# A change to a kernel

A Trainium2 kernel in raw Bass for eight cores. Each change is traced through the code before it is run; then its result is given, and at the end why.

## The inputs

From the reference program:

~~~python
kernel_name = 'mk_macaron_d2_jaxref_r8_d034b1'
~~~

The reference program's inputs, by name, type and shape, before any split over the cores:

~~~text
L0_attn_x: float32 [8, 256, 128]
L0_attn_Wqkv: float32 [384, 128]
L0_attn_Wproj: float32 [128, 128]
L0_attn_bproj: float32 [128]
L0_ffn_norm_g: float32 [128]
L0_ffn_norm_b: float32 [128]
L0_ffn_slot_g: float32 [128]
L0_ffn_slot_b: float32 [128]
L0_ffn_scale: float32 [1]
L0_ffn_slot_embeds: float32 [16, 64, 128]
L0_ffn_Wg: float32 [16, 128, 256]
L0_ffn_bg: float32 [16, 256]
L0_ffn_Wu: float32 [16, 128, 256]
L0_ffn_bu: float32 [16, 256]
L0_ffn_Wd: float32 [16, 256, 128]
L0_ffn_bd: float32 [16, 128]
L1_attn_Wq: float32 [128, 128]
L1_attn_Wk: float32 [128, 128]
L1_attn_Wv: float32 [128, 128]
L1_attn_Wo: float32 [128, 128]
L1_attn_bo: float32 [128]
L1_attn_proj: float32 [16, 32, 8]
L1_ffn_w1_w: float32 [512, 128]
L1_ffn_w1_s: float32 [512]
L1_ffn_w2_w: float32 [512, 128]
L1_ffn_w2_s: float32 [512]
L1_ffn_h1_w: float32 [512, 512]
L1_ffn_h1_s: float32 [512]
L1_ffn_h2_w: float32 [512, 512]
L1_ffn_h2_s: float32 [512]
L1_ffn_w3_w: float32 [128, 512]
L1_ffn_w3_s: float32 [128]
~~~

## The kernel

This version passes the check below. Parts that the changes do not touch are left out, as marked.

~~~python
from contextlib import ExitStack
import concourse.bass as bass
import concourse.mybir as mybir
import numpy as np
ALU = mybir.AluOpType
ACT = mybir.ActivationFunctionType
F32 = mybir.dt.float32
F32R = mybir.dt.float32r
BF16 = mybir.dt.bfloat16
I32 = mybir.dt.int32
U16 = mybir.dt.uint16
AX_X = mybir.AxisListType.X
AX_XY = mybir.AxisListType.XY
P = 128
CORES, SEQ, D = 8, 256, 128
PER = SEQ // P
EXPERTS, SLOTS, FE = 16, 64, 256
NSLOT = EXPERTS * SLOTS
ST = NSLOT // P
BANKS_L = ST // 2
UP_BIAS, UP = 4 * FE, 6 * FE
DOWN_BIAS, DOWN = 4 * D, 5 * D
UP_LOADS = ((0, 4), (4, 6), (6, 8))
DOWN_LOADS = ((0, 4), (4, 8))
LOADS = (("up", 0), ("up", 1), ("up", 2), ("down", 0), ("down", 1))
HEADS, HD = 16, 8
FEAT = 32
HF = HEADS * FEAT
FG = HF // P
HG = HEADS // FG
QK_BANKS = ((0, 6), (1, 3))
NORM_BANK = (3, 0)
KEY_ORDER = (1, 0)
PHI_BANK = ((0, 1), (4, 5))
VA = HG * HD + HG
HID = 512
HK = HID // P
# ... lines 38 to 57 stand in the diff
LN_TOTALS = dict(moments=2 * PER, var=PER, rstd=PER, z=PER, zturned=PER)
# ... lines 59 to 65 stand in the diff
TOTALS = {"m1": MOE_TOTALS, "f1": FFN_TOTALS}
EARLY = {}
LATE = {}
def columns(table, parts):
    at = 0
    for name, width in parts:
        table[name] = slice(at, at + width)
        at += width
    return at
# ... lines 75 to 79 left out
def build(nc, ins, out):
    with ExitStack() as ctx:
        def sb(name, shape, dtype=F32, scope=ctx):
            return scope.enter_context(nc.sbuf_tensor(name, shape, dtype))
        sems = {}
        def sem(name):
            stage, _, what = name.partition("_")
            if stage in ("m0", "m1", "f0", "f1") and what != "x":
                name = f"{stage[0]}_{what}"
            if name not in sems:
                sems[name] = ctx.enter_context(nc.semaphore(name))
            return sems[name]
# ... lines 92 to 94 left out
        def reached(name, value):
            return sem(name), value + earlier(name)
# ... lines 97 to 107 left out
        ident_r = sb("ident_r", [P, P], F32R)
# ... lines 109 to 111 left out
        z = {st: sb(f"z_{st}", [P, PER, D]) for st in STAGES}
        bn = {st: sb(f"bn_{st}", [P, PER, 6]) for st in STAGES}
        mom = {st: sb(f"mom_{st}", [P, PER, 2]) for st in STAGES}
        var = {st: sb(f"var_{st}", [P, PER]) for st in STAGES}
        rstd = {st: sb(f"rstd_{st}", [P, PER]) for st in STAGES}
        x_bias = sb("x_bias", [P, 2, PER, D])
        w3_half = sb("w3_half", [P, D])
        den_rows = sb("den_rows", [1, P + D + HEADS])
        qk_feat = sb("qk_feat", [P, 2, HF])
# ... lines 121 to 127 stand in the diff
        slot_col = sb("slot_col", [P, 2])
        slot_stat = sb("slot_stat", [P, ST, 8])
        slot_r = sb("slot_r", [P, 2, ST])
        moe = ExitStack()
# ... lines 132 to 138 stand in the diff
        negmax_s = sb("negmax_s", [P, ST], F32, moe)
        zsum_s = sb("zsum_s", [P, ST], F32, moe)
        rz_s = sb("rz_s", [P, ST], F32, moe)
# ... lines 142 to 150 stand in the diff
        la = ExitStack()
        la_zt = sb("la_zt", [P, SEQ], F32, la)
        la_v = sb("la_v", [P, PER, D + 2], F32, la)
        la_exp = sb("la_exp", [P, 2, SEQ], F32, la)
        la_min = sb("la_min", [P, 2, SEQ], F32, la)
        la_feat = sb("la_feat", [P, 2, SEQ], F32, la)
        la_kv = sb("la_kv", [P, D + HEADS], F32, la)
        la_den = sb("la_den", [P, PER, HEADS], F32, la)
# ... lines 159 to 176 left out
        sb("mixture_tiles", [P, MIXTURE_TILES], F32, beyond)
        experts = ExitStack()
        w_up = sb("w_up", [P, ST, UP], F32, experts)
        w_down = sb("w_down", [P, ST, DOWN], F32, experts)
# ... lines 181 to 187 left out
        act_lo = sb("act_lo", [P, 2, HK, SEQ], F32R, ffn)
        ffn.close()
        beyond.close()
        ps = ctx.enter_context(nc.psum_tensor("ps", [P, 8, 512], F32))
        block = ctx.enter_context(nc.Block())
        def half(i):
            return slice(i * P, i * P + P)
        def lt(name):
# ... lines 196 to 201 stand in the diff
            return [h * SH + j for j in range(SH) if ROWS_BY[h][j] == engine]
        @block.sync
        def _(sp):
            for h in range(2):
                sp.dma_start(slot_rows[:, h * SH:h * SH + SH, :].rearrange("p t d -> p (t d)"), ins["slot_embeds"][h])\
                    .then_inc(sem(f"ld_slots{h}"), 16)
            sp.dma_start(norm_rows[:], ins["norm_rows"]).then_inc(sem("ld_rows"), 16)
            for part, n in LOADS:
                dst, (a, b) = (w_up, UP_LOADS[n]) if part == "up" else (w_down, DOWN_LOADS[n])
# ... lines 211 to 218 left out
        def _(pool):
# ... lines 220 to 223 left out
            def affine_rows(st):
                gain, bias = (norm_rows[:, k * D:k * D + D].unsqueeze(1).broadcast_to([P, PER, D]) for k in range(2))
                if st == "m0":
# ... lines 227 to 229 left out
                pool.tensor_tensor(z_gained[:], z[st][:], gain, ALU.mult).then_inc(sem(f"{st}_affine"), 1)
                pool.wait_ge(*reached(f"{st}_affine", 1))
                pool.tensor_tensor(z_full[:], z_gained[:], bias, ALU.add).then_inc(sem(f"{st}_z_full"), 1)
            def with_bias(st, k, name):
# ... lines 234 to 236 left out
                pool.tensor_tensor(x_bias[:, k], x[:], lt(name).unsqueeze(1).broadcast_to([P, PER, D]), ALU.add)\
# ... lines 238 to 243 left out
            def slot_deviation(h):
                pool.wait_ge(sem("slot_var"), h + 1)
                cut = slice(h * SH, h * SH + SH)
                pool.tensor_tensor(slot_r[:, 1, cut], slot_r[:, 0, cut], half_power[:, 0:SH], ALU.pow).then_inc(sem("slot_rstd"), 1)
            def slot_norms(h):
                pool.wait_ge(sem("slot_shift"), h + 1)
                for t in rows_of(h, "P"):
                    pool.tensor_scalar(slot_rows[:, t, :], slot_rows[:, t, :], slot_r[:, 1, t:t + 1], slot_stat[:, t, 0:1], ALU.mult, ALU.add)\
# ... lines 252 to 254 left out
            pool.tensor_tensor(rstd["m0"][:], var["m0"][:], half_power[:, 0:PER], ALU.pow).then_inc(sem("m0_rstd"), PER)
            slot_norms(0)
            slot_deviation(1)
            affine_rows("m0")
            pool.wait_ge(sem("ld_late"), 16)
            pool.dma_start(ffw_hi[:], ins["ffw"][:, 0:H2]).then_inc(sem("ffw_hi"), 16)
# ... lines 261 to 263 left out
            reciprocal_deviation("m1")
            affine_rows("m1")
# ... lines 266 to 270 left out
            rows = fa_phi[:, 0, :].rearrange("p (h m) -> p h m", m=FEAT)
            pool.tensor_tensor(rows, rows, fa_shift[:, 0, :].unsqueeze(2).broadcast_to([P, HEADS, FEAT]), ALU.subtract).then_inc(sem("fa_subP"), 1)
            reciprocal_deviation("f1")
        @block.tensor
        def _(pe):
            def turn(dst, src):
                return pe.transpose(dst, src, ident)
            def keep_clock(bank, n):
                for _ in range(n):
                    pe.matmul(ps[:, bank, :], zeros[:, 0:P], zeros[:], start=True, stop=True, skip_group_check=True)
            def turn_tokens(st, banks):
                for i in range(PER):
                    pe.wait_ge(*reached(f"{st}_z", i + 1))
                    turn(ps[:, banks[i], 0:P], z[st][:, i, :])\
                        .then_inc(sem(f"{st}_zturned"), 1)
            def turn_slot_rows(h):
                for j in range(SH):
                    who = ROWS_BY[h][j]
                    pe.wait_ge(sem(f"slot_norm{who}{h}"), ROWS_BY[h][:j + 1].count(who))
                    mm = turn(ps[:, SLOT_BANK[h][j // 2], half(j % 2)], slot_rows[:, h * SH + j, :])
                    if j % 2:
                        mm.then_inc(sem("slot_turned"), 1)
            def moe_tensor(st):
                if st == "m0":
# ... lines 295 to 299 left out
                    keep_clock(0, WARM["rows"])
# ... lines 301 to 308 left out
                for k in range(BANKS_L):
                    if st == "m0":
# ... lines 311 to 314 left out
                    if st == "m1" and k == 3:
                        pe.wait_ge(sem("qk_feat"), 2)
                    for h in range(2):
                        t = 2 * k + h
                        mm = pe.matmul(ps[:, k, h * SEQ:h * SEQ + SEQ], slot_t[:, half(t)], zt[:],
                                       start=h == 0, stop=False, skip_group_check=True)
                    mm.then_inc(sem(f"{st}_logits"), 1)
                def dispatch_ready(k):
                    pe.wait_ge(*reached(f"{st}_disp_b" if k < 2 else f"{st}_disp_a", k % 2 + 1))
                def turn_dispatch(k):
# ... lines 325 to 327 left out
                    for i in range(PER):
                        for h in range(2):
                            mm = turn(ps[:, DISP_BANK[k], i * SEQ + h * P:i * SEQ + h * P + P], disp_t[:, 2 * k + h, half(i)])
                    mm.then_inc(sem(f"{st}_disp_turned"), 1)
                def slots(k):
# ... lines 333 to 335 left out
                    if k >= 2:
                        pe.wait_ge(*reached(f"{st}_slots_t", k - 1))
                    for i in range(PER):
                        mm = pe.matmul(ps[:, SUM_BANK[k], 0:2 * P], z_full[:, i, :], disp[:, k, i, :], start=i == 0, stop=i == PER - 1)
                    mm.then_inc(sem(f"{st}_slots"), 1)
                turn_dispatch(0)
                turn_dispatch(1)
                turn_dispatch(2)
                slots(0)
                turn_dispatch(3)
                slots(1)
                slots(2)
                pe.wait_ge(*reached(f"{st}_max_part", PER))
                for i in range(PER):
# ... lines 350 to 391 stand in the diff
                    for f in range(2):
# ... lines 393 to 440 stand in the diff
                pe.wait_ge(sem("ld_late"), 16)
                wqkv = lt("wqkv")
                for i in range(PER):
                    pe.wait_ge(sem(f"{st}_zt"), i + 1)
                    pe.matmul(ps[:, 2 + i, 0:D], la_zt[:, half(i)], wqkv[:, D:2 * D], start=True, stop=True).then_inc(sem(f"{st}_keys"), 1)
                pe.matmul(ps[:, 1, 0:SEQ], wqkv[:, 0:D], la_zt[:], start=True, stop=True).then_inc(sem(f"{st}_queries"), 1)
                for i in range(PER):
                    mm = pe.matmul(ps[:, 7, half(i)], la_zt[:, half(i)], wqkv[:, 2 * D:3 * D], start=True, stop=True)
                mm.then_inc(sem(f"{st}_values"), 1)
                pe.wait_ge(sem("den_rows"), 3)
                for i in range(PER):
                    pe.matmul(ps[:, 4 + i, 0:D + HEADS], den_rows[:, 0:P], den_rows[:, P:], start=True, stop=False, skip_group_check=True)
                pe.wait_ge(sem(f"{st}_v"), 1)
                pe.wait_ge(sem("la_ones"), 1)
                for i in range(PER):
                    pe.wait_ge(sem(f"{st}_kfeat"), i + 1)
                    mm = pe.matmul(ps[:, 6, 0:D + 1], la_feat[:, 0, half(i)], la_v[:, i, 0:D + 1], start=i == 0, stop=i == PER - 1)
                mm.then_inc(sem(f"{st}_kv_sums"), 1)
# ... lines 459 to 461 left out
                for i in range(PER):
                    pe.matmul(ps[:, 4 + i, 0:D + HEADS], la_feat[:, 1, half(i)], la_kv[:], start=False, stop=True, skip_group_check=True)\
                        .then_inc(sem(f"{st}_sums"), 1)
                keep_clock(0, WARM["la_sums"])
                for i in range(PER):
                    pe.wait_ge(sem(f"{st}_o"), i + 1)
                    turn(ps[:, 2 + i, 0:P], la_o[:, i, :]).then_inc(sem(f"{st}_oturned"), 1)
                for i in range(PER):
                    pe.wait_ge(sem(f"{st}_ot"), i + 1)
                    pe.matmul(ps[:, 7 * i, 0:D], la_ot[:, half(i)], lt("wproj"), start=True, stop=True).then_inc(sem(f"{st}_projected"), 1)
                for k, bank in QK_BANKS:
                    pe.matmul(ps[:, bank, :], lt("wqk_rows")[:, k * D:k * D + D], lt("proj_bd"), start=True, stop=True).then_inc(sem("qk_feat_ps"), 1)
                keep_clock(1, WARM[st])
            def ffn_tensor(st):
                def network(exact):
# ... lines 477 to 480 left out
                    for o in range(HK):
                        for bank, block in ((o, o), (4 + o, HK + o)):
                            pe.matmul(ps[:, bank, 0:SEQ], w[:, half(block)], view(fz_hi[:]), start=True, stop=False, skip_group_check=True)
                        pe.wait_ge(*reached(f"{st}_zlo", PER))
                        for bank, block, name in ((o, o, "gate"), (4 + o, HK + o, "up")):
                            pe.matmul(ps[:, bank, 0:SEQ], w[:, half(block)], view(fz_lo[:]), start=False, stop=True, skip_group_check=True)\
                                .then_inc(sem(f"{st}_{name}"), 1)
                    for layer in range(2):
                        def product(k, part, o):
                            at = (W12, H1)[layer] + k * HID + o * P
                            return pe.matmul(ps[:, 4 * layer + o, 0:SEQ], w[:, at:at + P], view(part[:, layer, k, :]),
                                             start=k == 0 and part is act_hi, stop=k == HK - 1 and part is act_lo, skip_group_check=True)
# ... lines 493 to 514 left out
                for k in range(HK):
                    pe.wait_ge(*reached(f"{st}_whole2", k + 1))
                    for i in range(PER):
                        mm = pe.matmul(ps[:, i, 0:D], act_whole[:, 2, k, half(i)], ffw[:, H2 + k * D:H2 + k * D + D], start=k == 0, stop=k == HK - 1)
                        if k == HK - 1:
                            mm.then_inc(sem(f"{st}_last"), 1)
                if st != "f1":
                    keep_clock(2, WARM[st])
            def favor_tensor(st):
# ... lines 524 to 526 left out
                def features(a):
                    pe.matmul(ps[:, 4 + a, :], fa_zt[:, half(a % 2)], qk_feat[:, a // 2, :], start=True, stop=True).then_inc(sem(f"{st}_xw"), 1)
                def norms(k):
                    pe.wait_ge(sem(f"{st}_sq"), k + 1)
                    for i in range(PER):
                        for r in range(2):
                            at = i * P + r * 64
                            mm = pe.matmul(ps[r * 64:r * 64 + 64, NORM_BANK[k], i * HEADS:i * HEADS + HEADS], fa_sq[:, k, at:at + 64],
                                           lt("headcols"), start=True, stop=True)
                    mm.then_inc(sem(f"{st}_norms"), 1)
# ... lines 537 to 545 left out
                for i in range(PER):
                    mm = pe.matmul(ps[:, 1, half(i)], fa_zt[:, half(i)], fw[:, 2 * D:3 * D], start=True, stop=True)
                mm.then_inc(sem(f"{st}_vrows"), 1)
# ... lines 549 to 555 left out
                for n, i in enumerate(KEY_ORDER):
                    pe.wait_ge(sem(f"{st}_exp"), n + 1)
                    for g in range(FG):
                        for r in range(2):
                            at = g * P + r * 64
                            mm = pe.matmul(ps[r * 64:r * 64 + 64, 2, g * VA:g * VA + VA], fa_phi[:, i, at:at + 64],
                                           fa_v[:, i, g, :], start=False, stop=n == PER - 1, skip_group_check=True)
                mm.then_inc(sem(f"{st}_kv_sums"), 1)
                for i in range(PER):
                    pe.wait_ge(sem(f"{st}_exp"), PER + i + 1)
                    for g in range(FG):
                        mm = turn(ps[:, PHI_BANK[i][g // 2], half(g % 2)], fa_phi[:, PER + i, half(g)])
                        if g % 2:
                            mm.then_inc(sem(f"{st}_phi_turned"), 1)
                pe.wait_ge(sem(f"{st}_kv"), 1)
                for i in range(PER):
                    for side in range(2):
                        pe.wait_ge(sem(f"{st}_phit{side}"), i + 1)
                    for g in range(FG):
                        for r in range(2):
                            mm = pe.matmul(ps[r * 64:r * 64 + 64, 6 + i, g * VA:g * VA + VA], fa_phit[:, i, g, r * 64:r * 64 + 64], fa_kv[:, g, :],
                                           start=True, stop=True)
                    mm.then_inc(sem(f"{st}_sums"), 1)
                keep_clock(3, WARM["fa_sums"])
                for i in range(PER):
                    pe.wait_ge(sem(f"{st}_o"), i + 1)
                    turn(ps[:, i, 0:P], fa_o[:, i, :]).then_inc(sem(f"{st}_oturned"), 1)
                for i in range(PER):
                    pe.wait_ge(sem(f"{st}_ot"), i + 1)
                    pe.matmul(ps[:, 4 + i, 0:D], fa_ot[:, half(i)], fw[:, 3 * D:4 * D], start=True, stop=True).then_inc(sem(f"{st}_projected"), 1)
# ... lines 586 to 589 left out
        def _(act):
            ffw_low = ffw[:, 0:H2].bitcast(U16).rearrange("p (c h) -> p c h", h=2)[:, :, 0]
            def low_halves(u):
                if u > 0:
                    act.wait_ge(sem("inexact_sum"), u)
                act.activation(differs[:], ffw_low[:, u * LOW:u * LOW + LOW], ACT.Copy, accum_out=inexact_sum[:, u:u + 1])\
                    .then_inc(sem("inexact_sum"), 1)
            def moe_scalar(st):
                def exponentials(k):
                    act.wait_ge(*reached(f"{st}_max_s", k + 1))
                    for h in range(2):
                        t = 2 * k + h
                        act.activation(disp_t[:, t, :], ps[:, k, h * SEQ:h * SEQ + SEQ], ACT.Exp, bias=negmax_s[:, t:t + 1],
                                       accum_out=zsum_s[:, t:t + 1]).then_inc(sem(f"{st}_exp"), 1)
                def dispatch(k):
                    act.wait_ge(*reached(f"{st}_disp_turned", k + 1))
                    act.copy(disp[:, k].rearrange("p i n -> p (i n)"), ps[:, DISP_BANK[k], :]).then_inc(sem(f"{st}_disp_a"), 1)
                def slots_out(k):
                    act.wait_ge(*reached(f"{st}_slots", k + 1))
                    act.copy(slots_t[:, 2 * k * P:2 * k * P + 2 * P], ps[:, SUM_BANK[k], 0:2 * P]).then_inc(sem(f"{st}_slots_t"), 1)
                def combine_weights(k):
                    act.wait_ge(*reached(f"{st}_shifted", k + 1))
                    act.activation(comb[:, 2 * k:2 * k + 2, :].rearrange("p t n -> p (t n)"), ps[:, k, :], ACT.Exp).then_inc(sem(f"{st}_comb"), 1)
                if st == "m0":
# ... lines 614 to 616 left out
                    act.copy(ident_r[:], ident).then_inc(sem("ident_r"), 1)
# ... lines 618 to 626 left out
                def tokens_out(i):
                    act.wait_ge(*reached(f"{st}_zturned", i + 1))
                    act.activation(zt[:, half(i)], ps[:, 4 + i, 0:P], ACT.Identity, bias=early_col("norm_b"), scale=early_col("norm_g"))\
                        .then_inc(sem(f"{st}_zt{i}"), 1)
                if st == "m0":
# ... lines 632 to 639 left out
                for k in range(BANKS_L):
                    exponentials(k)
                dispatch(2)
                slots_out(0)
                dispatch(3)
                slots_out(1)
                slots_out(2)
                slots_out(3)
                for k in range(BANKS_L):
# ... lines 649 to 675 stand in the diff
                    act.preload_act_table(ACT.Exp)
            def linear_attention_scalar(st):
                for i in range(PER):
                    act.wait_ge(sem(f"{st}_zturned"), i + 1)
                    act.copy(la_zt[:, half(i)], ps[:, 7 * i, 0:P]).then_inc(sem(f"{st}_zt"), 1)
                for i in range(PER):
                    act.wait_ge(sem(f"{st}_keys"), i + 1)
                    act.activation(la_exp[:, 0, half(i)], ps[:, 2 + i, 0:D], ACT.Exp).then_inc(sem(f"{st}_kexp"), 1)
# ... lines 684 to 686 left out
                act.copy(la_v[:, :, 0:D], ps[:, 7, 0:SEQ].rearrange("p (i c) -> p i c", i=PER)).then_inc(sem(f"{st}_v"), 1)
                for i in range(PER):
                    act.wait_ge(sem(f"{st}_oturned"), i + 1)
                    act.copy(la_ot[:, half(i)], ps[:, 2 + i, 0:P]).then_inc(sem(f"{st}_ot"), 1)
                act.wait_ge(sem("ld_ffw"), 16)
                for u in range(CHECKS_LA):
                    low_halves(u)
                for k, bank in QK_BANKS:
                    act.wait_ge(sem("qk_feat_ps"), k + 1)
                    act.mul(qk_feat[:, k, :], ps[:, bank, :], QK_SCALE).then_inc(sem("qk_feat"), 1)
            def ffn_scalar(st):
                for i in range(PER):
                    act.wait_ge(*reached(f"{st}_zturned", i + 1))
                    act.copy(fz_hi[:, half(i)], ps[:, 6 + i, 0:P]).then_inc(sem(f"{st}_zhi"), 1)
# ... lines 701 to 704 left out
                def rounded(o):
                    act.wait_ge(*reached(f"{st}_mixed", o + 1))
                    act.copy(act_hi[:, 0, o, :], act_whole[:, 0, o, :]).then_inc(sem(f"{st}_hi0"), 1)
# ... lines 708 to 713 left out
                act.preload_act_table(ACT.Gelu)
                for layer in range(2):
                    for o in range(HK):
                        act.wait_ge(*reached(f"{st}_hidden{layer}", o + 1))
                        scale = scales[:, (2 + layer) * HK + o:(2 + layer) * HK + o + 1]
                        if layer == 0:
                            act.activation(act_hi[:, 1, o, :], ps[:, o, 0:SEQ], ACT.Gelu, scale=scale).then_inc(sem(f"{st}_hi1"), 1)
                        act.activation(act_whole[:, layer + 1, o, :], ps[:, 4 * layer + o, 0:SEQ], ACT.Gelu, scale=scale)\
# ... lines 722 to 724 left out
            def favor_scalar(st):
                for i in range(PER):
                    act.wait_ge(sem(f"{st}_zturned"), i + 1)
                    act.copy(fa_zt[:, half(i)], ps[:, 6 + i, 0:P]).then_inc(sem(f"{st}_zt"), 1)
# ... lines 729 to 733 left out
                act.copy(fa_phi[:, 0, :], ps[:, 4, :]).then_inc(sem(f"{st}_copied"), 1)
                squares(1)
                def exponentials(tiles):
                    for a in tiles:
# ... lines 738 to 742 left out
                for i in range(PER):
                    act.mul(fa_v[:, i, :, 0:HG * HD], ps[:, 1, half(i)].rearrange("p (g d) -> p g d", g=FG), rstd[st][:, i:i + 1])\
# ... lines 745 to 752 left out
                for i in range(PER):
                    act.wait_ge(sem(f"{st}_oturned"), i + 1)
                    act.copy(fa_ot[:, half(i)], ps[:, i, 0:P]).then_inc(sem(f"{st}_ot"), 1)
# ... lines 756 to 760 left out
        def _(dve):
            def normalise(st):
                go = Steps(f"{st}_moments")
                a, b = (1.0 + LN_EPS, LN_EPS * LN_EPS) if st[0] == "m" else (1.0, LN_EPS)
                for i in range(PER):
# ... lines 766 to 772 left out
                    dve.tensor_scalar(var[st][:, i:i + 1], mom[st][:, i, 1:2], a, b, ALU.mult, ALU.add).then_inc(sem(f"{st}_var"), 1)
            def scaled(st):
                for i in range(PER):
                    dve.wait_ge(*reached(f"{st}_rstd", i + 1))
                    dve.tensor_scalar(z[st][:, i, :], x[:, i, :], mom[st][:, i, 0:1], rstd[st][:, i:i + 1], ALU.subtract, ALU.mult)\
                        .then_inc(sem(f"{st}_z"), 1)
            def first_moments():
                go = Steps("m0_moments")
                dve.wait_ge(sem("ld_first"), 16)
                for i in range(PER):
                    dve.bn_stats(bn["m0"][:, i, :], x[:, i, :]).then_inc(*go.step())
                for i in range(PER):
                    dve.wait_ge(go.sem, i + 1)
                    dve.bn_aggr(mom["m0"][:, i, :], bn["m0"][:, i, :]).then_inc(*go.step())
                dve.wait_ge(go.sem, go.n)
                dve.tensor_scalar(var["m0"][:], mom["m0"][:, :, 1], 1.0 + LN_EPS, LN_EPS * LN_EPS, ALU.mult, ALU.add).then_inc(sem("m0_var"), PER)
# ... lines 789 to 792 left out
            def slot_moments(h):
# ... lines 794 to 797 left out
                cut = slice(h * SH, h * SH + SH)
                dve.tensor_scalar(slot_r[:, 0, cut], slot_stat[:, cut, 1], LN_EPS, None, ALU.add).then_inc(sem("slot_var"), 1)
            def slots_turned_out(h):
                dve.wait_ge(sem("slot_turned"), 2 * h + 2)
                dve.wait_ge(sem("slot_col"), 2)
                dve.tensor_scalar(slot_t[:, h * 512 + 2 * P:h * 512 + 512], ps[:, SLOT_BANK[h][1], 0:2 * P], slot_col[:, 0:1], slot_col[:, 1:2],
                                  ALU.mult, ALU.add).then_inc(sem("slot_tV"), 1)
            def token_out(st, i):
                dve.wait_ge(*reached(f"{st}_zturned", i + 1))
                dve.tensor_scalar(zt[:, half(i)], ps[:, 4 + i, 0:P], early_col("norm_g"), early_col("norm_b"), ALU.mult, ALU.add)\
                    .then_inc(sem(f"{st}_zt{i}"), 1)
            def logit_maximum(st, k):
                dve.wait_ge(*reached(f"{st}_logits", k + 1))
                dve.tensor_reduce(negmax_s[:, 2 * k:2 * k + 2], ps[:, k, :].rearrange("p (t n) -> p t n", t=2), AX_X, ALU.max, negate=True)\
                    .then_inc(sem(f"{st}_max_s"), 1)
            def slot_norms(h):
                dve.wait_ge(sem("slot_shift"), h + 1)
                for t in rows_of(h, "V"):
                    dve.tensor_scalar(slot_rows[:, t, :], slot_rows[:, t, :], slot_r[:, 1, t:t + 1], slot_stat[:, t, 0:1], ALU.mult, ALU.add)\
                        .then_inc(sem(f"slot_normV{h}"), 1)
            def slot_shift(h):
                dve.wait_ge(sem("slot_rstd"), h + 1)
                cut = slice(h * SH, h * SH + SH)
                dve.scalar_tensor_tensor(slot_stat[:, cut, 0], slot_stat[:, cut, 0], -1.0, slot_r[:, 1, cut], ALU.mult, ALU.mult)\
                    .then_inc(sem("slot_shift"), 1)
            def slot_columns():
                dve.wait_ge(sem("ld_first"), 16)
                for k, name in enumerate(("slot_g", "slot_b")):
                    dve.tensor_tensor(slot_col[:, k:k + 1], early_col(name), early_col("scale"), ALU.mult).then_inc(sem("slot_col"), 1)
            def moe_vector(st):
                if st == "m0":
# ... lines 829 to 843 left out
                    for k in range(1, BANKS_L):
                        logit_maximum(st, k)
                    dve.memset(eout[:, :, D:D + 2], 2.0).then_inc(sem("twos"), 1)
                else:
# ... lines 848 to 850 left out
                    for k in range(BANKS_L):
                        logit_maximum(st, k)
                for k in range(2):
                    dve.wait_ge(*reached(f"{st}_disp_turned", k + 1))
                    dve.tensor_copy(disp[:, k].rearrange("p i n -> p (i n)"), ps[:, DISP_BANK[k], :]).then_inc(sem(f"{st}_disp_b"), 1)
                dve.wait_ge(*reached(f"{st}_exp", ST))
                for i in range(PER):
                    dve.tensor_reduce(max_part[:, half(i)], ps[:, 0:BANKS_L, :].rearrange("p k (h i n) -> p i n k h", h=2, i=PER)[:, i],
                                      AX_XY, ALU.max).then_inc(sem(f"{st}_max_part"), 1)
                dve.reciprocal(rz_s[:], zsum_s[:]).then_inc(sem(f"{st}_rz"), 1)
                dve.wait_ge(*reached(f"{st}_max_turned", 1))
                dve.tensor_reduce(negmax_n[:], ps[:, 6, 0:SEQ].rearrange("p (i s) -> p i s", i=PER), AX_X, ALU.max, negate=True)\
                    .then_inc(sem(f"{st}_negmax_n"), 1)
                def biased(t):
# ... lines 865 to 903 stand in the diff
                    dve.tensor_reduce(inexact_max[0:1, 1:2], ps[0:1, 4, 0:P], AX_X, ALU.max).then_inc(sem("inexact_max"), 1)
                    dve.wait_ge(sem("inexact_max"), 2)
                    dve.tensor_scalar(inexact[:], inexact_max[0:1, 1:2], 0.0, None, ALU.not_equal).then_inc(sem("inexact"), 1)
                for i in range(PER):
                    dve.wait_ge(*reached(f"{st}_combined", i + 1))
                    dve.reciprocal(zcol[:, i:i + 1], ps[:, 6 + i, D:D + 1]).then_inc(sem(f"{st}_zcol"), 1)
                    dve.wait_ge(*reached(f"{st}_zcol", i + 1))
                    dve.scalar_tensor_tensor(x[:, i, :], ps[:, 6 + i, 0:D], zcol[:, i:i + 1], x[:, i, :], ALU.mult, ALU.add).then_inc(sem(f"{st}_x"), 1)
            def linear_attention_vector(st):
                def key_features(i):
                    dve.wait_ge(sem(f"{st}_kexp"), i + 1)
                    dve.tensor_scalar(la_min[:, 0, half(i)], la_exp[:, 0, half(i)], 1.0, None, ALU.min).then_inc(sem(f"{st}_kmin"), 1)
                    dve.wait_ge(sem(f"{st}_kmin"), i + 1)
                    dve.scalar_tensor_tensor(la_feat[:, 0, half(i)], ps[:, 2 + i, 0:D], 0.0, la_min[:, 0, half(i)], ALU.max, ALU.add)\
# ... lines 918 to 926 left out
                dve.scalar_tensor_tensor(la_feat[:, 1, :], ps[:, 1, 0:SEQ], 0.0, la_min[:, 1, :], ALU.max, ALU.add).then_inc(sem(f"{st}_qfeat"), 1)
                dve.wait_ge(sem("ld_late"), 16)
                dve.wait_ge(sem(f"{st}_kv_sums"), 1)
                dve.tensor_scalar(la_kv[:, D:D + HEADS], lt("headcols"), ps[:, 6, D:D + 1], None, ALU.mult).then_inc(sem(f"{st}_kv"), 1)
                dve.tensor_tensor(la_kv[:, 0:D], ps[:, 6, 0:D], lt("headmask"), ALU.mult).then_inc(sem(f"{st}_kv"), 1)
# ... lines 932 to 934 left out
                for i in range(PER):
                    dve.wait_ge(sem(f"{st}_divide"), i + 1)
                    dve.tensor_tensor(la_o[:, i, :].rearrange("p (h d) -> p h d", d=HD), ps[:, 4 + i, 0:D].rearrange("p (h d) -> p h d", d=HD),
                                      la_den[:, i, :].unsqueeze(2).broadcast_to([P, HEADS, HD]), ALU.mult).then_inc(sem(f"{st}_o"), 1)
                dve.wait_ge(sem(f"{st}_xbias"), 1)
                for i in range(PER):
                    dve.wait_ge(sem(f"{st}_projected"), i + 1)
                    dve.tensor_tensor(x[:, i, :], ps[:, 7 * i, 0:D], x_bias[:, 0, i, :], ALU.add).then_inc(sem(f"{st}_x"), 1)
            def ffn_vector(st):
# ... lines 944 to 950 left out
                for i in range(PER):
                    dve.wait_ge(*reached(f"{st}_zhi", i + 1))
                    dve.tensor_tensor(fz_lo[:, half(i)], ps[:, 6 + i, 0:P], as32(fz_hi[:, half(i)]), ALU.subtract).then_inc(sem(f"{st}_zlo"), 1)
                scales = lt("ffn_s")
                for o in range(HK):
                    dve.wait_ge(*reached(f"{st}_up", o + 1))
                    dve.wait_ge(*reached(f"{st}_silu", o + 1))
                    dve.scalar_tensor_tensor(act_whole[:, 0, o, :], ps[:, 4 + o, 0:SEQ], scales[:, HK + o:HK + o + 1], silu_out[:, o, :],
                                             ALU.mult, ALU.mult).then_inc(sem(f"{st}_mixed"), 1)
# ... lines 960 to 962 left out
                if st == "f0":
                    w3 = ffw[:, H2:].rearrange("p (k d) -> p k d", k=HK)
                    dve.tensor_scalar(w3_half[:], lt("w3_s"), 0.5, None, ALU.mult).then_inc(sem("w3_half"), 1)
                    dve.wait_ge(sem("w3_half"), 1)
                    dve.wait_ge(sem("ld_ffw"), 16)
                    dve.tensor_tensor(w3, w3, w3_half[:].unsqueeze(1).broadcast_to([P, HK, D]), ALU.mult).then_inc(sem("w3_scaled"), 1)
                for o in range(HK):
                    low(1, o, "whole1")
                for i in range(PER):
                    dve.wait_ge(*reached(f"{st}_last", i + 1))
                    dve.tensor_tensor(x[:, i, :], ps[:, i, 0:D], x[:, i, :], ALU.add).then_inc(sem(f"{st}_x"), 1)
            def favor_vector(st):
                def by_head(ap):
                    return ap.rearrange("p (h m) -> p h m", m=FEAT)
                def maximum(a):
                    dve.wait_ge(sem(f"{st}_xw"), a + 1)
                    dve.tensor_reduce(fa_max[:, a, :], by_head(ps[:, 4 + a, :]), AX_X, ALU.max).then_inc(sem(f"{st}_max"), 1)
                def shift(a):
                    i = a % PER
                    dve.wait_ge(sem(f"{st}_max"), a + 1)
                    dve.wait_ge(sem(f"{st}_norms"), a // PER + 1)
                    dve.wait_ge(sem(f"{st}_rstd"), i + 1)
                    dve.scalar_tensor_tensor(fa_shift[:, a, :], ps[:, NORM_BANK[a // PER], i * HEADS:i * HEADS + HEADS], rstd[st][:, i:i + 1],
                                             fa_max[:, a, :], ALU.mult, ALU.add).then_inc(sem(f"{st}_shift"), 1)
                def subtract(a):
                    dve.wait_ge(sem(f"{st}_shift"), a + 1)
                    dve.tensor_tensor(by_head(fa_phi[:, a, :]), by_head(ps[:, 4 + a, :]),
                                      fa_shift[:, a, :].unsqueeze(2).broadcast_to([P, HEADS, FEAT]), ALU.subtract).then_inc(sem(f"{st}_sub"), 1)
# ... lines 991 to 995 left out
                shift(0)
# ... lines 997 to 1002 left out
                dve.tensor_tensor(fa_kv[:], ps[:, 2, 0:FG * VA].rearrange("p (g v) -> p g v", g=FG), lt("featmask").unsqueeze(1).broadcast_to([P, FG, VA]),
                                  ALU.mult).then_inc(sem(f"{st}_kv"), 1)
# ... lines 1005 to 1011 left out
                for i in range(PER):
                    dve.wait_ge(sem(f"{st}_sums"), i + 1)
                    dve.tensor_scalar(den[i], sums[i][:, :, HG * HD:], ATT_EPS * FEAT, None, ALU.add).then_inc(*go.step())
# ... lines 1015 to 1017 left out
                    dve.tensor_tensor(fa_o[:, i, :].rearrange("p (g h d) -> p g h d", g=FG, h=HG),
                                      sums[i][:, :, 0:HG * HD].rearrange("p g (h d) -> p g h d", h=HG),
                                      den[i].unsqueeze(3).broadcast_to([P, FG, HG, HD]), ALU.mult).then_inc(sem(f"{st}_o"), 1)
                dve.wait_ge(sem(f"{st}_xbias"), 1)
                for i in range(PER):
                    dve.wait_ge(sem(f"{st}_projected"), i + 1)
                    dve.tensor_tensor(x[:, i, :], ps[:, 4 + i, 0:D], x_bias[:, 1, i, :], ALU.add).then_inc(sem(f"{st}_x"), 1)
            for st in STAGES:
                {"m": moe_vector, "l": linear_attention_vector, "f": ffn_vector}[st[0]](st) if st != "fa" else favor_vector(st)
def arrange(a):
# ... lines 1028 to 1031 left out
    rows = lambda m, k: np.ascontiguousarray(m.reshape(k, P, -1).transpose(1, 0, 2).reshape(P, -1))
# ... lines 1033 to 1058 left out
    down = np.concatenate([by_pair(a["L0_ffn_Wd"].reshape(EXPERTS, 2, P, D).transpose(0, 2, 1, 3)), by_slot(a["L0_ffn_bd"])], 2)
# ... lines 1060 to 1077 left out
~~~

## The check

Each version is built for the chip and then run in the instruction-level simulator with its race detector on. The run must end, and the outputs must be finite and agree with the reference within bounds. A version can fail by a data race, a semaphore race, a deadlock, NaN or inf, wrong values, a read of memory that it has not written, or a refusal by the build. The simulator fills memory that was never written with NaN and refuses most reads of bytes that still belong to an earlier tile.

## Change 1, to the kernel above

~~~diff
--- before.py
+++ after.py
@@ -38,20 +38,19 @@
 W12, H1 = 2 * HID, 2 * HID + HK * HID
 H2 = H1 + HK * HID
 FFW = H2 + HK * D
-LOW = H2 // ST
+LOW = H2 // 4
 LN_EPS = 1e-5
 ATT_EPS = 1e-6
 QK_SCALE = HD ** -0.5
-MIXTURE_TILES = 13568
+MIXTURE_TILES = 14592
 SLOT_BANK = ((2, 6), (3, 7))
 DISP_BANK = (4, 5, 6, 4)
 SUM_BANK = (7, 5, 7, 5)
 ROWS_BY = ("PPAA", "VVAA")
 TOKENS = PER * D
-CHECKS_LA = 2
-CHECKS_M1 = (0, 1, 2, 3, 4, 5)
-CHECKED = 6
-LEAD = 4
+CHECKS = 4
+CHECKS_LA = 1
+HALF_T = ST // 2
 WARM = {"start": 14, "tokens": 6, "rows": 4, "slots": 2, "m0": 10, "la_kv": 2, "la_sums": 3, "la": 0, "m1": 10, "f0": 4, "fa_sums": 3, "fa": 8}
 STAGES = ("m0", "la", "m1", "f0", "fa", "f1")
 BEFORE = dict(zip(STAGES, ("ld",) + STAGES[:-1]))
@@ -59,7 +58,7 @@
 MOE_TOTALS = dict(
     LN_TOTALS, zt0=1, zt1=1, affine=1, z_full=1, logits=BANKS_L, max_s=BANKS_L, exp=ST, rz=1, disp_turned=BANKS_L,
     disp_a=BANKS_L // 2, disp_b=BANKS_L // 2, slots=BANKS_L, slots_t=BANKS_L, max_part=PER, max_turned=1, negmax_n=1, shifted=BANKS_L,
-    comb=BANKS_L, gate_up=ST, biased=ST, gelu=ST, hmid=ST, hturned=ST, hmid_t=ST, down=ST, eout=ST, combined=PER, zcol=PER)
+    comb=BANKS_L, gate_up=ST, biased=ST, gelu=ST // 2, hmid=ST // 2, hturned=ST, hmid_t=ST, down=ST // 2, eout=ST // 2, combined=PER, zcol=PER)
 FFN_TOTALS = dict(
     LN_TOTALS, zhi=PER, zlo=PER, gate=HK, up=HK, silu=HK, mixed=HK, hidden0=HK, hidden1=HK, whole1=HK, whole2=HK, last=PER,
     **{f"{part}{layer}": HK for part in ("hi", "lo") for layer in range(2)})
@@ -121,7 +120,7 @@
         ffw = sb("ffw", [P, FFW])
         ffw_hi = sb("ffw_hi", [P, H2], F32R)
         differs = sb("differs", [P, LOW])
-        inexact_sum = sb("inexact_sum", [P, ST])
+        inexact_sum = sb("inexact_sum", [P, CHECKS])
         inexact_max = sb("inexact_max", [P, 2])
         inexact = sb("inexact", [1, 1], I32)
         slot_t = sb("slot_t", [P, NSLOT])
@@ -132,7 +131,7 @@
         zt = sb("zt", [P, SEQ], F32, moe)
         z_full = sb("z_full", [P, PER, D], F32, moe)
         z_gained = sb("z_gained", [P, PER, D], F32, moe)
-        gate_up = sb("gate_up", [P, LEAD, 2 * FE], F32, moe)
+        gate_up = sb("gate_up", [P, ST // 2, 2 * FE], F32, moe)
         disp_t = sb("disp_t", [P, ST, SEQ], F32, moe)
         disp = sb("disp", [P, BANKS_L, PER, 2 * P], F32, moe)
         comb = sb("comb", [P, ST, SEQ], F32, moe)
@@ -142,9 +141,8 @@
         max_part = sb("max_part", [P, SEQ], F32, moe)
         negmax_n = sb("negmax_n", [P, PER], F32R, moe)
         slots_t = sb("slots_t", [P, NSLOT], F32, moe)
-        gate = sb("gate", [P, 2, FE], F32, moe)
-        hmid = sb("hmid", [P, 2, FE], F32, moe)
-        hmid_t = sb("hmid_t", [P, LEAD, FE], F32, moe)
+        gate = sb("gate", [P, HALF_T, FE], F32, moe)
+        hmid_t = sb("hmid_t", [P, ST, FE], F32, moe)
         eout = sb("eout", [P, ST, D + 2], F32, moe)
         zcol = sb("zcol", [P, PER], F32, moe)
         moe.close()
@@ -196,6 +194,11 @@
             return late[:, LATE[name]]
         def early_col(name):
             return early[:, EARLY[name]]
+        gate_up_late = disp_t[:].rearrange("p t n -> p (t n)").rearrange("p (t n) -> p t n", n=2 * FE)
+        hmid = disp[:].rearrange("p k i n -> p (k i n)").rearrange("p (t f) -> p t f", f=FE)
+        def gate_up_of(t, n, cols):
+            tile, at = (gate_up, t) if t < HALF_T else (gate_up_late, t - HALF_T)
+            return tile[:, at:at + n, cols]
         slot_rows = disp[:].rearrange("p k i n -> p (k i n)")[:, 0:NSLOT].rearrange("p (t d) -> p t d", t=ST)
         SH = ST // 2
         def rows_of(h, engine):
@@ -350,42 +353,45 @@
                     mm = turn(ps[:, 6, half(i)], max_part[:, half(i)])
                 mm.then_inc(sem(f"{st}_max_turned"), 1)
                 slots(3)
-                pe.wait_ge(*reached(f"{st}_negmax_n", 1))
-                if st == "m0":
-                    pe.wait_ge(sem("ident_r"), 1)
-                for k in range(BANKS_L):
-                    for i in range(PER):
-                        mm = pe.matmul(ps[:, k, :].rearrange("p (h i n) -> p i h n", h=2, i=PER)[:, i],
-                                       negmax_n[:, i:i + 1].broadcast_to([P, P]),
-                                       ident_r[:].unsqueeze(1).broadcast_to([P, 2, P]),
-                                       start=False, stop=i == PER - 1, skip_group_check=True)
-                    mm.then_inc(sem(f"{st}_shifted"), 1)
+                def shift():
+                    pe.wait_ge(*reached(f"{st}_negmax_n", 1))
+                    if st == "m0":
+                        pe.wait_ge(sem("ident_r"), 1)
+                    for k in range(BANKS_L):
+                        for i in range(PER):
+                            mm = pe.matmul(ps[:, k, :].rearrange("p (h i n) -> p i h n", h=2, i=PER)[:, i],
+                                           negmax_n[:, i:i + 1].broadcast_to([P, P]),
+                                           ident_r[:].unsqueeze(1).broadcast_to([P, 2, P]),
+                                           start=False, stop=i == PER - 1, skip_group_check=True)
+                        mm.then_inc(sem(f"{st}_shifted"), 1)
                 def gate_and_up(t):
                     pe.wait_ge(*reached(f"{st}_slots_t", BANKS_L if t == 1 else t // 2 + 1))
-                    if t >= 2:
-                        pe.wait_ge(*reached(f"{st}_biased", t - 1))
+                    if t >= HALF_T:
+                        pe.wait_ge(*reached(f"{st}_biased", t - HALF_T + 1))
                     for n, (a, _) in enumerate(UP_LOADS):
                         if st == "m0" and a == t:
                             pe.wait_ge(sem(f"ld_up{n}"), 16)
                     for e in range(2):
-                        mm = pe.matmul(ps[e * SLOTS:e * SLOTS + SLOTS, 4 + t % 2, :], slots_t[:, t * P + e * SLOTS:t * P + e * SLOTS + SLOTS],
+                        mm = pe.matmul(ps[e * SLOTS:e * SLOTS + SLOTS, 4 + t % HALF_T, :], slots_t[:, t * P + e * SLOTS:t * P + e * SLOTS + SLOTS],
                                        w_up[:, t, e * 2 * FE:e * 2 * FE + 2 * FE], start=True, stop=True)
                     mm.then_inc(sem(f"{st}_gate_up"), 1)
                 def turn_hidden(t):
-                    pe.wait_ge(*reached(f"{st}_hmid", t + 1))
-                    if t < 2:
+                    pe.wait_ge(*reached(f"{st}_hmid", t // 2 + 1))
+                    if t < HALF_T:
                         pe.wait_ge(*reached(f"{st}_comb", t + 1))
                     else:
-                        pe.wait_ge(*reached(f"{st}_hmid_t", t - 1))
+                        pe.wait_ge(*reached(f"{st}_hmid_t", t - HALF_T + 1))
                     for f in range(2):
-                        mm = turn(ps[:, t % 2, half(f)], hmid[:, t % 2, half(f)])
+                        mm = turn(ps[:, t % HALF_T, half(f)], hmid[:, t, half(f)])
                     mm.then_inc(sem(f"{st}_hturned"), 1)
                 def down(t):
                     pe.wait_ge(*reached(f"{st}_hmid_t", t + 1))
-                    if t < 2:
-                        pe.wait_ge(*reached(f"{st}_comb", t + 3))
-                    else:
-                        pe.wait_ge(*reached(f"{st}_eout", t - 1))
+                    bank = 4 + t // 2 % 2
+                    if t % 2 == 0:
+                        if t < HALF_T:
+                            pe.wait_ge(*reached(f"{st}_biased", HALF_T + t // 2 + 1))
+                        else:
+                            pe.wait_ge(*reached(f"{st}_eout", t // 2 - 1))
                     for n, (a, _) in enumerate(DOWN_LOADS):
                         if st == "m0" and a == t:
                             pe.wait_ge(sem(f"ld_down{n}"), 16)
@@ -393,48 +399,39 @@
                         for e in range(2):
                             rows = slice(e * SLOTS, e * SLOTS + SLOTS)
                             at = e * 2 * D + f * D
-                            mm = pe.matmul(ps[rows, 2 + t % 2, 0:D], hmid_t[:, t % LEAD, f * P + e * SLOTS:f * P + e * SLOTS + SLOTS],
+                            mm = pe.matmul(ps[rows, bank, half(t % 2)], hmid_t[:, t, f * P + e * SLOTS:f * P + e * SLOTS + SLOTS],
                                            w_down[:, t, at:at + D], start=f == 0, stop=f == 1, skip_group_check=True)
-                    mm.then_inc(sem(f"{st}_down"), 1)
-                def combine(t, tiles=range(PER)):
-                    pe.wait_ge(*reached(f"{st}_eout", t + 1))
-                    if t == 0:
-                        pe.wait_ge(*reached(f"{st}_comb", BANKS_L))
-                        pe.wait_ge(*reached(f"{st}_slots_t", BANKS_L))
-                        if st == "m0":
-                            pe.wait_ge(sem("twos"), 1)
-                    for i in tiles:
-                        mm = pe.matmul(ps[:, 6 + i, 0:D + 1], comb[:, t, half(i)], eout[:, t, 0:D + 1], start=t == 0, stop=t == ST - 1)
-                        if t == ST - 1:
-                            mm.then_inc(sem(f"{st}_combined"), 1)
-                for t in range(LEAD):
+                    if t % 2:
+                        mm.then_inc(sem(f"{st}_down"), 1)
+                def combine(t, i):
+                    pe.wait_ge(*reached(f"{st}_eout", t // 2 + 1))
+                    mm = pe.matmul(ps[:, 6 + i, 0:D + 1], comb[:, t, half(i)], eout[:, t, 0:D + 1], start=t == 0, stop=t == ST - 1)
+                    if t == ST - 1:
+                        mm.then_inc(sem(f"{st}_combined"), 1)
+                gate_and_up(0)
+                shift()
+                for t in range(1, ST):
                     gate_and_up(t)
-                for u in range(0, ST, 2):
-                    pair = (u, u + 1)
-                    for t in pair:
-                        turn_hidden(t)
-                    for t in pair:
-                        if t + LEAD < ST:
-                            gate_and_up(t + LEAD)
-                    for t in pair:
-                        if t >= 2:
-                            down(t - 2)
-                    for t in pair:
-                        if t >= LEAD:
-                            combine(t - LEAD)
-                if st == "m1":
-                    pe.wait_ge(*reached("m1_biased", ST))
-                    pe.wait_ge(sem("inexact_max"), 1)
-                    turn(ps[0:1, 4, 0:P], inexact_max[:, 0:1]).then_inc(sem("inexact_turned"), 1)
-                down(ST - 2)
-                down(ST - 1)
-                combine(ST - 4)
-                combine(ST - 3, (0,))
-                combine(ST - 2, (0,))
-                combine(ST - 1, (0,))
-                combine(ST - 3, (1,))
-                combine(ST - 2, (1,))
-                combine(ST - 1, (1,))
+                for t in range(HALF_T):
+                    turn_hidden(t)
+                for t in range(HALF_T):
+                    down(t)
+                for t in range(HALF_T, ST):
+                    turn_hidden(t)
+                if st == "m0":
+                    pe.wait_ge(sem("twos"), 1)
+                for t in range(HALF_T):
+                    for i in range(PER):
+                        combine(t, i)
+                for t in range(HALF_T, ST):
+                    down(t)
+                for pair in ((4, 5), (6, 7)):
+                    for i in range(PER):
+                        for t in pair:
+                            combine(t, i)
+                    if st == "m1" and pair[0] == 4:
+                        pe.wait_ge(sem("inexact_max"), 1)
+                        turn(ps[0:1, 4, 0:P], inexact_max[:, 0:1]).then_inc(sem("inexact_turned"), 1)
                 keep_clock(2, WARM[st])
             def linear_attention_tensor(st):
                 turn_tokens(st, (0, 7))
@@ -649,27 +646,27 @@
                     combine_weights(k)
                 act.preload_act_table(ACT.Gelu)
                 def gelu(t):
-                    act.wait_ge(*reached(f"{st}_biased", t + 1))
-                    if t >= 2:
-                        act.wait_ge(*reached(f"{st}_hmid", t - 1))
-                    act.activation(gate[:, t % 2, :], gate_up[:, t % LEAD, 0:FE], ACT.Gelu).then_inc(sem(f"{st}_gelu"), 1)
+                    act.wait_ge(*reached(f"{st}_biased", t + 2))
+                    if t >= HALF_T:
+                        act.wait_ge(*reached(f"{st}_hmid", (t - HALF_T) // 2 + 1))
+                    at = t % HALF_T
+                    act.activation(gate[:, at:at + 2, :], gate_up_of(t, 2, slice(0, FE)), ACT.Gelu).then_inc(sem(f"{st}_gelu"), 1)
                 def hidden_out(t):
                     act.wait_ge(*reached(f"{st}_hturned", t + 1))
-                    if t >= LEAD:
-                        act.wait_ge(*reached(f"{st}_down", t - LEAD + 1))
-                    act.copy(hmid_t[:, t % LEAD, :], ps[:, t % 2, 0:FE]).then_inc(sem(f"{st}_hmid_t"), 1)
+                    act.copy(hmid_t[:, t, :], ps[:, t % HALF_T, 0:FE]).then_inc(sem(f"{st}_hmid_t"), 1)
                 gelu(0)
-                gelu(1)
-                for u in range(0, ST, 2):
-                    pair = (u, u + 1)
-                    for t in pair:
-                        hidden_out(t)
-                    for t in pair:
-                        if t + 2 < ST:
-                            gelu(t + 2)
-                    for t in pair:
-                        if st == "m1" and t in CHECKS_M1:
-                            low_halves(CHECKS_LA + CHECKS_M1.index(t))
+                gelu(2)
+                if st == "m1":
+                    low_halves(CHECKS_LA)
+                gelu(4)
+                for t in range(HALF_T):
+                    hidden_out(t)
+                gelu(6)
+                for t in range(HALF_T, ST):
+                    hidden_out(t)
+                if st == "m1":
+                    for u in range(CHECKS_LA + 1, CHECKS):
+                        low_halves(u)
                 if st == "m1":
                     act.preload_act_table(ACT.Silu)
                 else:
@@ -865,39 +862,30 @@
                     if t == 0:
                         dve.wait_ge(*reached(f"{st}_rz", 1))
                     dve.wait_ge(*reached(f"{st}_gate_up", t + 1))
-                    if t >= LEAD:
-                        dve.wait_ge(*reached(f"{st}_hmid", t - LEAD + 1))
-                    dve.scalar_tensor_tensor(gate_up[:, t % LEAD, :], ps[:, 4 + t % 2, :], rz_s[:, t:t + 1], w_up[:, t, UP_BIAS:], ALU.mult, ALU.add)\
+                    dve.scalar_tensor_tensor(gate_up_of(t, 1, slice(0, 2 * FE)), ps[:, 4 + t % HALF_T, :], rz_s[:, t:t + 1], w_up[:, t, UP_BIAS:], ALU.mult, ALU.add)\
                         .then_inc(sem(f"{st}_biased"), 1)
                 def mix(t):
-                    dve.wait_ge(*reached(f"{st}_gelu", t + 1))
-                    if t >= 2:
-                        dve.wait_ge(*reached(f"{st}_hturned", t - 1))
-                    dve.tensor_tensor(hmid[:, t % 2, :], gate_up[:, t % LEAD, FE:2 * FE], gate[:, t % 2, :], ALU.mult).then_inc(sem(f"{st}_hmid"), 1)
+                    dve.wait_ge(*reached(f"{st}_gelu", t // 2 + 1))
+                    at = t % HALF_T
+                    dve.tensor_tensor(hmid[:, t:t + 2, :], gate_up_of(t, 2, slice(FE, 2 * FE)), gate[:, at:at + 2, :], ALU.mult).then_inc(sem(f"{st}_hmid"), 1)
                 def experts_out(t):
-                    dve.wait_ge(*reached(f"{st}_down", t + 1))
-                    dve.tensor_tensor(eout[:, t, 0:D], ps[:, 2 + t % 2, 0:D], w_down[:, t, DOWN_BIAS:], ALU.add).then_inc(sem(f"{st}_eout"), 1)
-                for t in (0, 1):
+                    dve.wait_ge(*reached(f"{st}_down", t // 2 + 1))
+                    dve.tensor_tensor(eout[:, t:t + 2, 0:D], ps[:, 4 + t // 2 % 2, 0:2 * D].rearrange("p (t d) -> p t d", t=2),
+                                      w_down[:, t:t + 2, DOWN_BIAS:], ALU.add).then_inc(sem(f"{st}_eout"), 1)
+                for t in range(HALF_T):
                     biased(t)
-                for t in (0, 1):
+                for t in (0, 2):
                     mix(t)
-                for t in (2, 3):
-                    biased(t)
-                for u in range(0, ST, 2):
-                    pair = (u, u + 1)
-                    for t in pair:
-                        if t + 2 < ST:
-                            mix(t + 2)
-                    for t in pair:
-                        if t + LEAD < ST:
-                            biased(t + LEAD)
-                    for t in pair:
-                        if t >= 2:
-                            experts_out(t - 2)
-                    if st == "m1" and u == CHECKED - 2:
-                        dve.wait_ge(sem("inexact_sum"), ST)
-                        dve.tensor_reduce(inexact_max[:, 0:1], inexact_sum[:], AX_X, ALU.max).then_inc(sem("inexact_max"), 1)
-                for t in (ST - 2, ST - 1):
+                    biased(t + 4)
+                    biased(t + 5)
+                for t in (4, 6):
+                    mix(t)
+                for t in (0, 2):
+                    experts_out(t)
+                if st == "m1":
+                    dve.wait_ge(sem("inexact_sum"), CHECKS)
+                    dve.tensor_reduce(inexact_max[:, 0:1], inexact_sum[:], AX_X, ALU.max).then_inc(sem("inexact_max"), 1)
+                for t in (4, 6):
                     experts_out(t)
                 if st == "m1":
                     dve.wait_ge(sem("inexact_turned"), 1)
~~~

### Trace

1. The diff in order.
- Constants: `LOW` = `H2 // 4`, `MIXTURE_TILES` +1024, `CHECKS`/`CHECKS_LA`, `HALF_T` = 4.
- `MOE_TOTALS`: `gelu`, `hmid`, `down` and `eout` become 4.
- Tiles: `inexact_sum` 4 wide, `gate` [P,4,256], `hmid_t` [P,8,256]; own `hmid` removed.
- Views: `gate_up_late` over `disp_t`, `hmid` over `disp`.
- PE: `shift` follows `gate_and_up(0)`; gate/up on banks 4-7, turns on 0-3, down on 4/5, combine on 6/7.
- ACT: paired `gelu`, new `hidden_out` order, checks moved.
- DVE: paired `mix` and `experts_out`, new order.

2. Sizes. `H2` = 1024+2048+2048 = 5120, so `LOW` = 1280 and four checks cover 5120. The new mixture tiles, in elements: 768 (`zt`, `z_full`, `z_gained`) + 2048 each for `gate_up`, `disp_t`, `disp`, `comb` = 8960; three 8-wide columns 8984; `max_part` 9240; `negmax_n` 9242; `slots_t` 10266; `gate` 11290; `hmid_t` 13338; `eout` 14378; `zcol` 14380. That is under 14592, with the same slack of about 210 as before (13356 of 13568). `w_up` therefore still starts past them. By the tile sizes alone, total growth is 4096 + 2560 − 16 = 6640 bytes; some allocations are left out, so the whole SBUF total cannot be formed. A rough sum of the visible tiles lands a few KiB under 208 KiB.

3. Does any tile of the `la` scope overwrite the `eout` twos that m1 needs? The visible `la` tiles take about 2,200 elements from the start of the region, while `eout` starts near 13,300. The column survives.

4. Views. `disp_t` is 8×256 = 2048, seen as 4×512. `disp` is 4×2×256 = 2048, seen as 8×256. Both divide. `gate_up_of(t, 1, ...)` yields [P,1,512] against [P,512] inputs: 512 elements per partition each. The Trainium skill does not say that the unit dimension matters; no printed line shows a refusal.

5. Can `biased(4)` overwrite `disp_t` while it is being turned? It waits for `gate_up` 5. All `turn_dispatch` calls precede that on PE, and the Trainium skill's TensorE page says matmuls start and complete in program order. Their results also passed through `disp_turned`, `slots` and `slots_t` 4, which `gate_and_up(1)` awaits. The exponentials that wrote it were awaited by `dve.wait_ge(*reached(f"{st}_exp", ST))`. Ordered.

6. Can `mix(0)` overwrite `disp` before `slots` reads it? `mix(0)` waits `gelu` 1; `gelu(0)` waits `biased` 2; `biased(1)` waits `gate_up` 2; `gate_and_up(1)` waits `slots_t` 4, hence all four `slots`. Closed.

7. Banks 4-7 for `gate_and_up`.
- t=0, bank 4: last held turned dispatch 3, copied by ACT before `slots(3)` can use `disp[:, 3]` (the wait itself is in omitted lines 333-335, unchanged).
- t=1, bank 5: `slots_t` 4 means ACT's last read of it is complete.
- t=2, bank 6: held turned maxima, read by the `negmax_n` reduction; `shift()` waits for it and runs before t=1.
- t=3, bank 7: `slots_t` 4.
- t=4 waits `biased` 1, t=7 waits `biased` 4: exactly the reader of that bank.

8. Moving `shift` past `gate_and_up(0)` touches banks 0-3 against bank 4, so no accumulation bit of banks 0-3 is cleared. `combine_weights` still waits `shifted`.

9. `turn_hidden(t)`: t=0 waits `hmid` 1 and `comb` 1; t=3 waits `hmid` 2 and `comb` 4; t=4 waits `hmid` 3 and `hmid_t` 1; t=7 waits `hmid` 4 and `hmid_t` 4. Bank t%4 was last read by `combine_weights(t)` or `hidden_out(t-4)`. Matches.

10. `down`: t=0, bank 4, waits `biased` 5, which is `biased(4)`, the last reader of bank 4. t=2, bank 5, waits `biased` 6. t=4 waits `eout` 1, t=6 waits `eout` 2. The odd tile's `start` clears bits over the bank by the PSUM page of the Trainium skill, but the even tile's sums are finished in other columns and only bits are cleared, not data. Within a tile, e=0 and e=1 write partitions 0-63 and 64-127, separate quadrants. The increment sits on the odd tile's last matmul, so `experts_out(0)` at `down` 1 sees both halves.

11. `combine` lost its waits for `comb` and `slots_t`. Banks 6 and 7 now carry gate/up 6 and 7. Could the first combine overwrite them unread? PE has passed `turn_hidden(6)`, `hmid` 4: `mix(6)`, gated by `gelu` 4, gated by `biased` 8. So both reads are done. `comb` 4 was awaited at `turn_hidden(3)`. `twos` is still awaited in m0.

12. Paired reuse of `gate`: `gelu(4)` waits `hmid` 1, `gelu(6)` `hmid` 2, the readers of those slots. `gelu(6)` waits `biased` 8, so both of its inputs exist. `mix(t)`'s other input follows from `gelu`'s wait on `biased`, which covers the same-engine read after write.

13. Deadlock by hand. DVE `biased` 0-3 needs PE only; `mix(0)` needs `gelu(0)`; ACT reaches it after `comb` 4. `gate_and_up(4..7)` need `biased` 1-4, all before `mix(0)`. `gelu(4)` needs `biased` 6 and `hmid` 1, both issued before `mix(4)`. `hidden_out(0..3)` need `turn_hidden(0..3)`, needing `hmid` 2. `gelu(6)` follows, then `mix(6)`. PE's `down(0..3)` need only `hmid_t` 4 and `biased` 6. `experts_out` 0 and 2 then free `down(4..7)`. No cycle.

14. m1 checks: u=0 in `la`, u=1 after `gelu(2)`, u=2,3 after `hidden_out(7)`; none waits on `eout`. DVE waits `inexact_sum` 4 before `experts_out(4)`. PE turns `inexact_max` into bank 4 after combining 4 and 5, which awaited `eout` 3, so `experts_out(4)` has read bank 4. DVE awaits `inexact_turned` only after `experts_out(6)`. No loop.

15. Totals: `gelu` 4, `hmid` 4, `down` 4, `eout` 4, `hturned` and `hmid_t` 8 are what one stage issues, so m1's offsets hold. `combined` rises for i=0 then i=1, matching the readers. `keep_clock(2, ...)` writes bank 2, whose reader `hidden_out(6)` was awaited by `down(6)`.

16. No fault appears. The riskiest new access is the combine onto banks 6 and 7 after gate/up used them, closed by `pe.wait_ge(*reached(f"{st}_hmid", t // 2 + 1))` at t=6. What remains open is the unformed SBUF total and the unit dimension in `biased`. The forecast is a pass.

Verdict before the run: it passes the check (chance of passing: 83 in 100).

### Result

The version passed the check. It also gave the right result on a Trainium2 chip.

## Why change 1 passed

A near version failed with a data race:

~~~text
RaceCondition: Single-core race (core 0)
WRITE(eout) without proper synchronization with prior op WRITE(w_up) that updates ld_up0 to 16, but this WRITE only waited on ld_up0 >= 0. The prior op is SDMA packets on HWDGE queue of SP (qSPDynamicHW) engines 0,1,2,3,4,5,6,7,8,9,10,11,12,13,14,15 (#3 on engine 0).
Prior Instruction I-55 :  SP DMACopy out=[dt.float32@w_up_set:[[12288, 128], [1, 6144]]] in=[dt.float32@in_w_up0_set:[[6144, 128], [1, 6144]]] queue=qSPDynamicHW mode=Copy oob_is_err=True cce_op=AluOpType.bypass single_packet=False ant_dge_precooked=True  update:S[ld_up0]+=16
[cut]
~~~

From that version to this one (the hunks that bear on the fault; 3 others are left out):

~~~diff
--- before.py
+++ after.py
@@ -43,5 +43,5 @@
 ATT_EPS = 1e-6
 QK_SCALE = HD ** -0.5
-MIXTURE_TILES = 13568
+MIXTURE_TILES = 14592
 SLOT_BANK = ((2, 6), (3, 7))
 DISP_BANK = (4, 5, 6, 4)
@@ -132,5 +132,5 @@
         z_full = sb("z_full", [P, PER, D], F32, moe)
         z_gained = sb("z_gained", [P, PER, D], F32, moe)
-        gate_up = sb("gate_up", [P, ST, 2 * FE], F32, moe)
+        gate_up = sb("gate_up", [P, ST // 2, 2 * FE], F32, moe)
         disp_t = sb("disp_t", [P, ST, SEQ], F32, moe)
         disp = sb("disp", [P, BANKS_L, PER, 2 * P], F32, moe)
@@ -143,5 +143,4 @@
         slots_t = sb("slots_t", [P, NSLOT], F32, moe)
         gate = sb("gate", [P, HALF_T, FE], F32, moe)
-        hmid = sb("hmid", [P, ST, FE], F32, moe)
         hmid_t = sb("hmid_t", [P, ST, FE], F32, moe)
         eout = sb("eout", [P, ST, D + 2], F32, moe)
~~~

The place where it could most easily have broken is the space reserved ahead of the weights. The loads into `w_up` are issued early on SP, while the mixture tiles are already in use. `MIXTURE_TILES = 14592` puts `w_up` past them, if `beyond` starts where `moe` did (lines left out). Per partition, the `moe` tiles end near 14380 elements: `eout` runs from about 13340 to about 14380, then `zcol`.

The near version kept 13568, with `gate_up` 8×512 and a separate `hmid` of 8×256, 4096 elements more. There `eout` ran from about 17440 to about 18480, while the first load filled 6144 elements, 13568 to 19712. The message names that pair: a write of `eout` against the copy into `w_up`, which raises `ld_up0`. The write is likely `dve.memset(eout[:, :, D:D+2], 2.0)`, since no printed line makes it await `ld_up0`.

Here `gate_up` is halved, its late tiles go to `disp_t`, and `hmid` is a view of `disp`. The new reuse is ordered: `gate_and_up(1)` awaits `slots_t` 4, so the dispatch turns and all four `slots` are done before `biased(4)` or `mix(0)` writes. The rule, from the code and message: a tile written while an early load may still be running must lie outside that load's range, or the write must be ordered after the load's completion, for instance by awaiting the load's semaphore, directly or through a chain of waits.

The trace in hindsight. Step 2 decided it: 14380 under 14592, with `w_up` after. It rested on left-out lines for the shared base, and its "few KiB under 208 KiB" is false for the visible tiles: the printed shapes that live beside `w_up` and `w_down` sum to about 191 KiB, some 17 KiB under, and the left-out tiles cannot be counted. Steps 5 and 6 closed the reuse of `disp_t` and `disp`. Step 7 leaned on left-out waits for bank 4.

Step 13 is false in two words of scope, harmlessly. It says "`biased` 0-3 needs PE only", but `biased(0)` also waits for `rz` 1. It says "need only `hmid_t` 4 and `biased` 6", but in m0 `down(0)` also waits for `ld_down0`.

The pass settles both doubts of step 16: the build accepted the SBUF total and the unit dimension in `biased`.

To carry over. When tiles grow in a region that a placeholder reserves ahead of early-loaded weights, sum every tile against the placeholder in elements and look for writes that await no load. When a view reuses another tile instead, trace the last reader of that tile to the first write through the view.
